# A change to a kernel

A Trainium2 kernel in raw Bass. Each change is traced through the code before it is run; then its result is given, and at the end why.

## The inputs

From the reference program:

~~~python
kernel_name = 'mk_decoder_postln_d4_seqx_r8_6f4fea'
~~~

The reference program's inputs, by name, type and shape:

~~~text
x: float32 [16, 128, 256]
ctx_2048: float32 [16, 128, 256]
mask_BxSxS2_ff0: float32 [16, 128, 128]
L0_attn_Wq: float32 [256, 2048]
L0_attn_Wk: float32 [256, 2048]
L0_attn_Wv: float32 [256, 2048]
L0_attn_Wa: float32 [256, 16]
L0_attn_ba: float32 [16]
L0_attn_Wb: float32 [256, 16]
L0_attn_bb: float32 [16]
L0_attn_Wg: float32 [256, 2048]
L0_attn_Wo: float32 [2048, 256]
L0_attn_qconv_w: float32 [2048, 1, 4]
L0_attn_qconv_b: float32 [2048]
L0_attn_kconv_w: float32 [2048, 1, 4]
L0_attn_kconv_b: float32 [2048]
L0_attn_vconv_w: float32 [2048, 1, 4]
L0_attn_vconv_b: float32 [2048]
L0_attn_ln_g: float32 [128]
L0_attn_ln_b: float32 [128]
L0_xattn_Wq: float32 [256, 256]
L0_xattn_bq: float32 [256]
L0_xattn_Wk: float32 [256, 256]
L0_xattn_bk: float32 [256]
L0_xattn_Wv: float32 [256, 256]
L0_xattn_bv: float32 [256]
L0_ffn_ln_gamma: float32 [256]
L0_ffn_ln_beta: float32 [256]
L0_ffn_spline_bases: float32 [64, 4, 16]
L0_ffn_spline_slopes: float32 [64, 4, 16]
L0_ffn_output_scale: float32 [64]
L1_attn_W_Q: float32 [16, 256, 16]
L1_attn_W_K: float32 [16, 256, 16]
L1_attn_W_V: float32 [16, 256, 16]
L1_attn_W_G: float32 [256, 256]
L1_attn_W_O: float32 [256, 256]
L1_attn_gn_weight: float32 [256]
L1_attn_gn_bias: float32 [256]
L1_xattn_wq: float32 [256, 256]
L1_xattn_bq: float32 [256]
L1_xattn_wkv: float32 [512, 256]
L1_xattn_bkv: float32 [512]
L1_xattn_wp: float32 [256, 256]
L1_xattn_bp: float32 [256]
L1_ffn_wq_gate: int32 [704, 256]
L1_ffn_s_gate: float32 [704]
L1_ffn_wq_up: int32 [704, 256]
L1_ffn_s_up: float32 [704]
L1_ffn_wq_down: int32 [256, 704]
L1_ffn_s_down: float32 [256]
L2_attn_w_q_down: float32 [192, 256]
L2_attn_q_norm_w: float32 [192]
L2_attn_w_q_up: float32 [3072, 192]
L2_attn_w_kv_down: float32 [128, 256]
L2_attn_kv_norm_w: float32 [64]
L2_attn_w_kv_up: float32 [4096, 64]
L2_attn_w_o: float32 [256, 2048]
L2_ffn_W_g: float32 [1024, 256]
L2_ffn_W_u: float32 [1024, 256]
L2_ffn_W_d: float32 [256, 1024]
L3_attn_W_in: float32 [8512, 256]
L3_attn_conv_w: float32 [4352, 1, 4]
L3_attn_conv_b: float32 [4352]
L3_attn_dt_bias: float32 [64]
L3_attn_A_log: float32 [64]
L3_attn_D_param: float32 [64]
L3_attn_norm_w: float32 [4096]
L3_attn_W_out: float32 [256, 4096]
L3_xattn_gamma: float32 []
L3_ffn_W1: float32 [1024, 256]
L3_ffn_B1: float32 [1024]
L3_ffn_W2: float32 [256, 1024]
L3_ffn_B2: float32 [256]
~~~

## The kernel

This version passes the check below. Parts that the changes do not touch are left out, as marked.

~~~python
import math
from contextlib import ExitStack
import numpy as np
import concourse.bass as bass
from concourse import mybir
F32 = mybir.dt.float32
BF16 = mybir.dt.bfloat16
I32 = mybir.dt.int32
ALU = mybir.AluOpType
ACT = mybir.ActivationFunctionType
AX = mybir.AxisListType
NB = 16
T = 128
D = 256
# ... lines 15 to 19 left out
        self.sem, self.base, self.total, self.seen = sem, base, total, 0
    def at(self, n):
        assert 0 < n <= self.total, (n, self.total)
        return self.sem, self.base + n
# ... lines 24 to 29 left out
        self.sem, self.n = sem, 0
# ... lines 31 to 42 left out
class Core:
# ... lines 44 to 55 left out
        self.R = self.at("R", [128, 4, D], F32)
# ... lines 57 to 60 left out
        sem = lambda name: ctx.enter_context(nc.semaphore(name))
# ... lines 62 to 67 left out
        self.own = {e: sem("own_" + e) for e in ("scalar", "vector", "gpsimd")}
        self.room = {}
    def at(self, name, shape, dt, off=None):
        size = int(np.prod(shape[1:])) * (2 if dt == BF16 else 4)
        size = -(-size // 32) * 32
        if off is None:
            if self.low < self.hole[1] and self.low + size > self.hole[0]:
                self.low = self.hole[1]
            off, self.low = self.low, self.low + size
        self.names += 1
        assert off + size <= 229360, (name, off + size)
        return self.nc.alloc_sbuf_tensor_at(f"{name}_{self.names}", list(shape), dt, offset=off)
    def f32(self, name, *shape):
        return self.at(name, [128, *shape], F32)
    def sets(self, n, name, *shape):
        return [self.f32(f"{name}{i}", *shape) for i in range(n)]
    def counter(self, engine, name, total):
        spare = self.spare.setdefault(engine, [])
        sem, base = spare.pop(0) if spare else (self.ctx.enter_context(self.nc.semaphore(f"{engine}_{name}")), 0)
# ... lines 87 to 90 left out
    def bank(self, n):
        return self.ps[:, n, :]
# ... lines 93 to 99 left out
    def store(self, sp):
# ... lines 101 to 104 left out
        sp.wait_ge(self.dma_out, 16 * NB)
# ... lines 106 to 130 left out
    def turn_scalar(self, act, n, g, banks):
        for h in range(2):
# ... lines 133 to 135 left out
            act.copy(out, self.bank(banks[h]).rearrange("p (b c t) -> p b c t", b=2, c=2)).then_inc(*self.xt.up)
    def xt_ready(self, n, g):
        return self.xt.at(8 * n + 2 * g + 2)
    def rsqrt(self, dve, own, x, eps, w, scale=None):
# ... lines 140 to 166 left out
    def norm_vector(self, dve, own, n, g, sums, R=None):
        R = R or self.R
# ... lines 169 to 176 left out
class Stage:
    LOADS, PLACE, REST, EARLY, ASIDE = 1, 0, None, False, {}
    def __init__(self, core, n):
        self.c, self.n, self.signals, self.prev, self.next, core.newest = core, n, {}, core.newest, None, self
# ... lines 181 to 183 left out
        core.low, core.hole = core.free0 + self.PLACE, (0, 0)
# ... lines 185 to 218 left out
class Delta(Stage):
    LOADS = 22
# ... lines 221 to 228 left out
        at, self.first, self.batch = 0, [], []
# ... lines 230 to 235 left out
    def load(self, sp):
# ... lines 237 to 246 left out
        for t in range(-4, self.U + self.LAG):
# ... lines 248 to 264 left out
            if 0 <= n < self.U:
# ... lines 266 to 272 left out
                if n == self.first[m] + self.BATCHES[m] - 1:
# ... lines 274 to 277 left out
                    P = 16 * self.BATCHES[m]
                    sp.dma_start(self.NB[0:P, :, :], self.Nd[m % 2].rearrange("u b k s t -> (u b k) s t")[0:P]).then_inc(self.nb_sem[m % 2], 16)
    def blocks_out(self, sp, m):
        P = 16 * self.BATCHES[m]
# ... lines 282 to 312 left out
        self.KQ, self.E, self.V, self.W = c.sets(2, "dKQ", 4, 2, 128), c.sets(2, "dE", 4, 132), c.sets(2, "dV", 512), c.sets(2, "dW", 512)
        self.G, self.O, self.L, self.GO = c.sets(2, "dG", 512), c.sets(2, "dO", 512), c.f32("dL", 512), c.f32("dGO", 512)
        self.TT, self.T, self.X = c.sets(4, "dTT", 512), c.sets(4, "dT", 4, 64), c.sets(2, "dX", 4, 64)
        self.NB, self.TB, self.TTB, self.tmp = c.f32("dNB", 32, 32), c.f32("dTB", 32, 32), c.f32("dTTB", 32, 32), c.f32("dtmp", 256)
# ... lines 317 to 326 left out
        self.sc, self.vt, self.x32, self.y32, self.x64, self.y64 = t("score", 2 * U), t("v_turned", U), t("x32", U), t("y32", U), t("x64", U), t("y64", U)
        self.wm, self.o, self.ot, self.accd = t("w", U), t("o", U), t("ot", U), t("acc", U)
        self.ck, self.cq, self.cv, self.hk, self.hq, self.hv = s("k0", U), s("q0", U), s("v0", U), s("k_tanh", U), s("q_tanh", U), s("v_tanh", U)
        self.vk, self.xc32, self.yc32, self.xc64, self.yc64 = s("v", U), s("x32", U), s("y32", U), s("x64", U), s("y64", U)
        self.wc, self.on, self.os, self.gt, self.ex = s("w", U), s("o", U), s("o_turned", U), s("gate", U), s("exp", U)
# ... lines 332 to 343 left out
    def tensor(self, pe):
        c, bank, room = self.c, self.c.bank, self.c.room
# ... lines 346 to 359 left out
        room[2] = room[3] = self.cummed.at(1)
        room[4] = self.cols.at(1)
        pe.wait_ge(*self.blank.at(1))
        for step, u, r, g, h in self.order():
# ... lines 364 to 425 left out
            elif step == "vt":
# ... lines 427 to 430 left out
                t.then_inc(*self.vt.up)
# ... lines 432 to 468 left out
    def scalar(self, act, own):
        c, bank, small = self.c, self.c.bank, self.small
# ... lines 471 to 475 left out
        for e, y in both:
            act.wait_ge(*self.abs_.at(e + 1))
            exp = own(act.activation(y, y, ACT.Exp, scale=-1.0))
        for e, y in both:
            act.wait_ge(own.sem, exp - 1 + e)
# ... lines 481 to 483 left out
        for step, u, r, g, h in self.order():
# ... lines 485 to 501 left out
            elif step == "v":
                act.wait_ge(*self.vp.at(u + 1))
                if u:
                    act.wait_ge(*self.vt.at(u))
# ... lines 506 to 514 left out
            elif step == "e":
# ... lines 516 to 522 left out
                e.then_inc(*self.ex.up)
            elif step == "x32":
                act.wait_ge(*self.x32.at(u + 1))
                act.copy(self.X[s][:, :, 0:32], bank(7)[:, 0:128].rearrange("p (b n) -> p b n", b=4)).then_inc(*self.xc32.up)
# ... lines 527 to 533 left out
            elif step == "x64":
                act.wait_ge(*self.x64.at(u + 1))
                act.copy(self.X[s][64:128, :, :], bank(7)[64:128, 0:256].rearrange("p (b n) -> p b n", b=4)).then_inc(*self.xc64.up)
# ... lines 537 to 540 left out
            elif step == "vt":
                act.wait_ge(*self.vt.at(u + 1))
                if u >= 2:
                    act.wait_ge(*self.wm.at(u - 1))
                act.activation(self.V[s][:, :], bank(6), ACT.Copy, scale=0.5).then_inc(*self.vk.up)
            elif step == "w":
# ... lines 547 to 549 left out
                act.copy(self.W[s][:, :], bank(6)).then_inc(*self.wc.up)
# ... lines 551 to 565 left out
    def vector(self, dve, own):
        c, bank, col, small = self.c, self.c.bank, self.col, self.small
        scale = math.log(128.0 ** -1 / 4)
# ... lines 569 to 612 left out
        for step, u, r, g, h in self.order():
# ... lines 614 to 634 left out
            elif step in ("s0", "s1"):
                i = int(step[1])
                dve.wait_ge(*self.sc.at(2 * u + i + 1))
                if i == 0:
                    dve.wait_ge(*self.ex.at(u + 1))
                    dve.wait_ge(*self.blank.at(1))
                    if u >= self.RING:
                        dve.wait_ge(*self.o.at(u - self.RING + 1))
                        m = self.batch[u - self.RING]
                        dve.wait_ge(self.n_sem[m % 2], 64 * sum(self.BATCHES[k] for k in range(m % 2, m + 1, 2)))
# ... lines 645 to 678 left out
    def gpsimd(self, pool, own):
# ... lines 680 to 688 left out
        for m, n in enumerate(self.BATCHES):
            P = 16 * n
            NB, TB, tmp = self.NB[0:P], self.TB[0:P], self.tmp[0:P]
# ... lines 692 to 701 left out
class SelfAttention(Stage):
# ... lines 703 to 713 left out
        self.QK, self.V = c.sets(2, "aQK", 2, 2, 512), c.sets(2, "aV", 4, D)
        self.S, self.P, self.PT, self.m = c.sets(2, "aS", 4, T), c.sets(2, "aP", 4, T), c.sets(2, "aPT", 512), c.sets(2, "am", 12)
        t, s, v = ((lambda name, n, e=e: self.sig(e, name, n)) for e in ("tensor", "scalar", "vector"))
        self.qk, self.vp, self.sc, self.pt, self.o = t("qk", 16), t("v", 8), t("s", 4), t("pt", 4), t("o", 4)
        self.qkc, self.ex, self.ptc = s("qk", 16), s("exp", 4), s("pt", 4)
# ... lines 719 to 724 left out
    def tensor(self, pe):
        c, bank, room = self.c, self.c.bank, self.c.room
        pe.wait_ge(self.dma[0], 64)
        for step, g, s in self.order():
# ... lines 729 to 750 left out
            elif step == "pt":
                pe.wait_ge(*room[7])
                pe.wait_ge(*self.ex.at(g + 1))
# ... lines 754 to 768 left out
    def scalar(self, act, own):
        c, bank = self.c, self.c.bank
        self.before(act)
        act.wait_ge(self.dma[0], 64)
        for step, g, s in self.order():
# ... lines 774 to 779 left out
            elif step == "s":
# ... lines 781 to 786 left out
                e.then_inc(*self.ex.up)
            elif step == "pt":
                act.wait_ge(*self.pt.at(g + 1))
                act.copy(self.PT[s][:, :], bank(7)).then_inc(*self.ptc.up)
            elif step == "close":
                c.turn_scalar(act, self.n, g, (2, 3))
    def vector(self, dve, own):
        c, bank = self.c, self.c.bank
        self.before(dve)
        dve.wait_ge(self.dma[0], 64)
        for step, g, s in self.order():
# ... lines 798 to 809 left out
            elif step == "o":
                dve.wait_ge(*self.ex.at(g + 1))
# ... lines 812 to 818 left out
class Spline(Stage):
    PLACE, REST, EARLY = 100000, 0, True
# ... lines 821 to 835 left out
        self.cs, self.oc, self.m = c.sets(2, "scs", 4, 8), c.sets(2, "soc", 4, 8), c.sets(2, "sm", 32)
# ... lines 837 to 857 left out
        c, bank, room = self.c, self.c.bank, self.c.room
        self.before(pe)
        for step, g, s in self.order():
# ... lines 861 to 885 left out
    def scalar(self, act, own):
        c, bank = self.c, self.c.bank
# ... lines 888 to 890 left out
        for step, g, s in self.order():
# ... lines 892 to 894 left out
            elif step == "oh":
                act.wait_ge(*self.oht.at(g + 1))
                act.copy(self.ohT[s][0:64, :], bank(1 + s)[0:64, :]).then_inc(*self.ohc.up)
# ... lines 898 to 904 left out
    def vector(self, dve, own):
        c, bank, run, BIG = self.c, self.c.bank, self.run, self.BIG
# ... lines 907 to 913 left out
        for step, g, s in self.order():
            bs = blk(g, 4)
            XN, oh, xs, m, sw, st = self.XN[s], self.oh[:, bs, :], self.xs[:, bs, :], self.m[s], self.sw[s], self.s8[s]
            cs, oc, ky, ts, pen = self.cs[s], self.oc[s], self.ky[s], self.ts[s], self.pen[s]
# ... lines 918 to 998 left out
        for step, g, s in self.order():
# ... lines 1000 to 1012 left out
class Retention(Stage):
    PLACE, REST, EARLY = 145440, 0, True
# ... lines 1015 to 1027 left out
        self.QT, self.KT, self.V, self.G = c.sets(2, "rQT", 2, 512), c.sets(2, "rKT", 2, 512), c.sets(2, "rV", 4, 2, D), c.sets(2, "rG", 4, D)
# ... lines 1029 to 1062 left out
        c, bank, room = self.c, self.c.bank, self.c.room
        pe.wait_ge(self.dma[0], 96)
        for step, u, k in self.order():
# ... lines 1066 to 1131 left out
    def scalar(self, act, own):
        c, bank = self.c, self.c.bank
        self.before(act)
        for step, u, k in self.order():
# ... lines 1136 to 1141 left out
            elif step == "o":
                act.wait_ge(*self.o.at(u + 1))
                act.copy(self.Y[s], bank(6)[:, 0:256].rearrange("p (i t) -> p i t", i=2)).then_inc(*self.yc.up)
# ... lines 1145 to 1157 left out
        c, bank = self.c, self.c.bank
# ... lines 1159 to 1162 left out
        for step, u, k in self.order():
# ... lines 1164 to 1219 left out
        for step, u, k in self.order():
# ... lines 1221 to 1229 left out
class Cross(Stage):
    PLACE, REST, EARLY, LOADS = 109056, 0, True, 2
# ... lines 1232 to 1246 left out
        self.QE, self.KE, self.VE, self.O, self.q12 = (c.sets(2, "x" + n, *z) for n, *z in (
            ("QE", 2, 2, 512), ("KE", 2, 2, 512), ("VE", 4, 2, D), ("O", 4, D), ("q12", 12)))
        self.XB, self.XA, self.XT, self.CT, self.OT, self.V = c.f32("xXB", 4, D), c.f32("xXA", 4, D), c.f32("xXT", 2, 512), c.f32("xCT", 2, 512), c.f32("xOT", 2, 512), c.f32("xV", 4, D)
        self.E, self.Y, self.MX, self.rc = c.sets(2, "xE", 4, 4, T), c.sets(2, "xY", 3, T), c.sets(2, "xMX", 2, T), c.sets(2, "xrc", 16)
# ... lines 1251 to 1253 left out
        self.sc, self.sh, self.tr, self.o, self.yt, self.otr, self.wo = (
            t("scores", 16), t("largest", 16), t("turned", 32), t("o", 16), t("y", 16), t("ot", 8), t("wo", 4))
        self.wtc, self.ctc, self.kc, self.vk, self.xtc, self.qc = s("w", 2), s("c", 8), s("k", 8), s("v", 8), s("x", 8), s("q", 8)
        self.ex, self.yc, self.otc = s("exp", 32), s("y", 16), s("ot", 8)
        self.ready, self.wa, self.xa, self.mx, self.xs, self.on, self.oa, self.sum = (
            v("ready", 1), v("w", 1), v("x", 4), v("max", 16), v("shift", 16), v("o", 16), v("oq", 4), v("sum", 4))
# ... lines 1260 to 1288 left out
    def scales(self, dve, own, out, x, s):
        n = x.shape[1]
        am, sc, rc = s[:, 0:n], s[:, n:2 * n], s[:, 2 * n:3 * n]
        dve.wait_ge(own.sem, own(dve.tensor_reduce(am, x, AX.X, ALU.max, apply_absolute_value=True)))
        dve.wait_ge(own.sem, own(dve.tensor_scalar(sc, am, float(np.float32(1.0) / np.float32(127.0)), 1e-8, ALU.mult, ALU.max)))
        dve.wait_ge(own.sem, own(dve.reciprocal(rc, sc)))
# ... lines 1295 to 1304 left out
        c, room = self.c, self.c.room
# ... lines 1306 to 1317 left out
    def tensor(self, pe):
        c, bank, room = self.c, self.c.bank, self.c.room
        self.before(pe)
        pe.wait_ge(self.dma[0], 128)
        for step, u, k in self.order():
# ... lines 1323 to 1373 left out
            elif step == "sh":
# ... lines 1375 to 1378 left out
                t.then_inc(*self.sh.up)
# ... lines 1380 to 1393 left out
            elif step == "o":
                if k == 0:
                    pe.wait_ge(*room[6])
                    pe.wait_ge(*self.ve.at(g + 1))
                    pe.wait_ge(*self.ex.at(2 * u + 2))
                for i in range(2):
                    for e in range(2):
                        for r in range(4):
                            E = self.E[y][:, r, 2 * i + e, :]
# ... lines 1403 to 1433 left out
    def scalar(self, act, own):
        c, bank = self.c, self.c.bank
        self.before(act)
        act.wait_ge(self.dma[0], 128)
        for step, u, k in self.order():
# ... lines 1439 to 1454 left out
            elif step == "v":
# ... lines 1456 to 1458 left out
                act.copy(self.V[:, blk(k, 2), :], bank(k).rearrange("p (b d) -> p b d", b=2)).then_inc(*self.vk.up)
# ... lines 1460 to 1471 left out
            elif step == "t":
# ... lines 1473 to 1477 left out
                a.then_inc(*self.ex.up)
            elif step == "o" and k == 1:
# ... lines 1480 to 1482 left out
                act.copy(self.Y[y][:, :, :], bank(6)[:, 0:384].rearrange("p (i t) -> p i t", i=3)).then_inc(*self.yc.up)
# ... lines 1484 to 1489 left out
    def vector(self, dve, own):
        c, bank = self.c, self.c.bank
        self.before(dve)
        dve.wait_ge(self.dma[0], 128)
        for step, u, k in self.order():
# ... lines 1495 to 1516 left out
            elif step == "s":
                dve.wait_ge(*self.sc.at(u + 1))
                if u >= 2:
                    dve.wait_ge(*self.sh.at(u - 1))
# ... lines 1521 to 1524 left out
            elif step == "sh":
                dve.wait_ge(*self.sh.at(u + 1))
# ... lines 1527 to 1531 left out
            elif step == "y":
# ... lines 1533 to 1535 left out
                dve.wait_ge(own.sem, own(dve.reciprocal(
# ... lines 1537 to 1540 left out
                dve.tensor_tensor(self.O[gs][:, j, :].rearrange("p (h d) -> p h d", d=16), bank(7)[:, 0:256].rearrange("p (h d) -> p h d", d=16),
                                  bc(self.rc[y][:, :], 16, True), ALU.mult).then_inc(*self.on.up)
            elif step == "oq":
                dve.wait_ge(*self.on.at(4 * g + 4))
                self.scales(dve, own, self.O[gs][:, :, :], self.O[gs][:, :, :], self.q12[1]).then_inc(*self.oa.up)
            elif step == "wo":
# ... lines 1547 to 1550 left out
                a.then_inc(*self.sum.up)
                dve.wait_ge(*self.sum.at(g + 1))
                c.norm_vector(dve, own, self.n, g, [0] * 4)
    def gpsimd(self, pool, own):
# ... lines 1555 to 1557 left out
        for step, u, k in self.order():
# ... lines 1559 to 1565 left out
            elif step == "v" and k == 1:
                pool.wait_ge(*self.vk.at(2 * g + 2))
                if g >= 2:
                    pool.wait_ge(*self.o.at(4 * g - 4))
                pool.wait_ge(own.sem, own(pool.tensor_tensor(self.V[:, :, :], self.V[:, :, :], bc(self.bv[:, :], 4), ALU.add)))
# ... lines 1571 to 1576 left out
            elif step == "oq":
                pool.wait_ge(*self.oa.at(g + 1))
                self.rounded(pool, own, self.O[gs][:, :, :], self.q12[1]).then_inc(*self.oq.up)
                if g:
                    pool.wait_ge(*self.sum.at(g))
                pool.tensor_tensor(self.XB[:, :, :], c.X[:, blk(g, 4), :], bc(self.bp[:, :], 4), ALU.add).then_inc(*self.xb.up)
class Gated(Stage):
    PLACE, REST, EARLY = 137248, 0, True
# ... lines 1585 to 1613 left out
        c, bank, room = self.c, self.c.bank, self.c.room
        for step, g, n in self.order():
# ... lines 1616 to 1644 left out
        c, bank = self.c, self.c.bank
        self.before(act)
        act.wait_ge(self.dma[0], 96)
        for step, g, n in self.order():
# ... lines 1649 to 1657 left out
        c, bank = self.c, self.c.bank
# ... lines 1659 to 1662 left out
        for step, g, n in self.order():
# ... lines 1664 to 1685 left out
class Latent(Stage):
    PLACE, REST, EARLY, LOADS = 28800, 0, True, 2
# ... lines 1688 to 1714 left out
        self.up, self.sc, self.pt, self.o, self.acc = t("up", 96), t("s", 64), t("p", 64), t("o", 32), t("acc", 32)
        self.ac, self.bcs, self.sqs, self.kept = s("a", 4), s("b", 4), s("sq", 4), s("kept", 12)
        self.lat, self.ex, self.otc = s("lat", 64), s("exp", 64), s("o", 32)
        self.cn, self.rot, self.kr, self.m2, self.qa = v("cn", 4), v("rot", 8), v("kr", 4), v("m2", 32), v("qa", 64)
        self.mx, self.rc, self.ptc = v("max", 64), v("recip", 64), v("pt", 64)
# ... lines 1720 to 1724 left out
        for step, g in shared(0):
# ... lines 1726 to 1738 left out
    TURNS = ((0, 128), (128, 64), (192, 128))
    def tensor(self, pe):
        c, bank, room = self.c, self.c.bank, self.c.room
        self.before(pe)
        pe.wait_ge(self.dma[1], 112)
        for step, g, u, e in self.order():
# ... lines 1745 to 1771 left out
            elif step in ("tr0", "tr1", "tr2"):
                i = int(step[2])
                lo, n = self.TURNS[i]
# ... lines 1775 to 1798 left out
            elif step == "s":
# ... lines 1800 to 1807 left out
                room[b] = self.ex.at(2 * u + e + 1)
# ... lines 1809 to 1839 left out
    def scalar(self, act, own):
        c, bank = self.c, self.c.bank
# ... lines 1842 to 1844 left out
        for step, g, u, e in self.order():
            s, gs = u % 4, g % 2
            if step == "a":
                n, i = divmod(g, 2)
                rows = 64 if i else 128
                act.wait_ge(*self.am.at(g + 1))
                act.copy(self.q[0:rows, i, 8 * n:8 * n + 8, :].rearrange("p (q e) n -> p q (e n)", e=2)[:, :, 64:192],
# ... lines 1852 to 1869 left out
            elif step in ("tr0", "tr1", "tr2"):
                i = int(step[2])
                n = self.TURNS[i][1]
# ... lines 1873 to 1883 left out
            elif step == "q":
# ... lines 1885 to 1888 left out
                act.copy(self.QA[s][lat, e, :], bank(3)[lat, :]).then_inc(*self.lat.up)
            elif step == "s":
# ... lines 1891 to 1896 left out
                x.then_inc(*self.ex.up)
            elif step == "o":
                act.wait_ge(*self.o.at(u + 1))
                act.copy(self.M2[s][:, :], bank(5)).then_inc(*self.otc.up)
            elif step == "close":
                c.turn_scalar(act, self.n, g, (6, 7))
    def vector(self, dve, own):
        c, bank = self.c, self.c.bank
# ... lines 1905 to 1908 left out
        for step, g, u, e in self.order():
# ... lines 1910 to 1948 left out
            elif step == "s":
# ... lines 1950 to 1953 left out
                dve.wait_ge(*self.ex.at(2 * u + e + 1))
                if u >= 4:
                    dve.wait_ge(*self.pn.at(2 * u - 8 + e + 1))
                dve.reciprocal(me[:, 8:12], me[:, 4:8]).then_inc(*self.rc.up)
# ... lines 1958 to 1962 left out
            elif step == "close":
                dve.wait_ge(*self.acc.at(u + 1))
                sums = [own(dve.tensor_tensor(c.R[:, x, :], bank(x // 2)[:, blk(x % 2, 256)], c.X[:, 4 * g + x, :], ALU.add))
                        for x in range(4)]
                c.norm_vector(dve, own, self.n, g, sums)
    def gpsimd(self, pool, own):
        self.before(pool)
        for step, g, u, e in self.order():
            if step == "s":
                pool.wait_ge(*self.rc.at(2 * u + e + 1))
# ... lines 1973 to 1982 stand in the diff
        self.w2, self.w2b = c.f32("qw2", 8, D), c.at("qw2b", [128, 8, D], BF16)
        self.b1, self.b2 = c.f32("qb1", 1024), c.f32("qb2", D)
        self.g1 = c.f32("qg", 16)
    def load(self, sp):
        i = self.ins
# ... lines 1988 to 1990 left out
    def buffers(self):
        c = self.c
        self.XQ, self.H, self.m = c.sets(2, "qXQ", 4, D), c.sets(4, "qH", 1024), c.sets(2, "qm", 24)
        self.QT = [c.at(f"qQT{i}", [128, 2, 512], BF16) for i in range(2)]
        self.HT = [c.at(f"qHT{i}", [128, 8, 128], BF16) for i in range(2)]
        self.R, self.mg = [c.f32("qR0", 4, D), c.f32("qR1", 4, D)], c.f32("qmg", 2)
        self.flat = [w[:, :, :].rearrange("p c n -> p (c n)") for w in (self.w1, self.w2)]
        self.small = [w[:, :, :].rearrange("p c n -> p (c n)") for w in (self.w1b, self.w2b)]
        t, s, v, p = ((lambda name, n, e=e: self.sig(e, name, n)) for e in ("tensor", "scalar", "vector", "gpsimd"))
        self.wt, self.wb, self.wm, self.ws, self.magic = t("w_turned", 2), t("w_all", 2), v("wmax", 4), v("wscale", 2), v("magic", 1)
        self.wr, self.wc, self.wq = s("w_round", 2), p("w_clip", 2), s("w_cast", 2)
        self.xm, self.xr, self.xc, self.qt, self.qtc, self.xb = v("xmax", 4), s("xround", 4), v("xclip", 4), t("qt", 4), s("qt", 4), p("xb", 4)
# ... lines 2003 to 2017 stand in the diff
            pe.wait_ge(*room[7])
            pe.wait_ge(*self.wm.at(u + 1))
            pe.transpose(bank(7)[0:1, 0:128], self.g1[:, u:u + 1], c.ident[:, :]).then_inc(*self.wt.up)
            pe.wait_ge(*self.wm.at(u + 3))
            pe.matmul(bank(7)[:, 128:129], c.ones[0:1, :], self.g1[0:1, 2 + u:3 + u], start=True, stop=True).then_inc(*self.wb.up)
            room[7] = self.ws.at(u + 1)
        elif step == "xcast":
# ... lines 2025 to 2031 left out
    def tensor(self, pe):
        c, bank, room = self.c, self.c.bank, self.c.room
        for step, u, h in self.order():
            g, b = divmod(u, 4)
# ... lines 2036 to 2045 left out
            elif step == "ht":
# ... lines 2047 to 2051 left out
                t.then_inc(*self.ht.up)
# ... lines 2053 to 2064 left out
    def scalar_step(self, act, step, u):
# ... lines 2066 to 2073 left out
        elif step == "xround":
# ... lines 2075 to 2080 left out
        elif step == "xcast":
# ... lines 2082 to 2085 left out
    def scalar(self, act, own):
        c = self.c
        for step, u, h in self.order():
# ... lines 2089 to 2097 left out
            elif step == "ht":
                act.wait_ge(*self.ht.at(u + 1))
# ... lines 2100 to 2103 left out
    def vector_step(self, dve, own, step, u):
# ... lines 2105 to 2113 left out
        elif step == "wall":
# ... lines 2115 to 2118 left out
            dve.tensor_scalar(g1[:, 8 + u:9 + u], g1[:, 4 + u:5 + u], 1.0 / 16129.0, None, ALU.mult)
            then(dve.reciprocal(g1[:, 6 + u:7 + u], g1[:, 4 + u:5 + u]))
            dve.tensor_scalar(g1[:, 6 + u:7 + u], g1[:, 6 + u:7 + u], 127.0, None, ALU.mult).then_inc(*self.ws.up)
        elif step == "xmax":
            m = self.m[u % 2]
# ... lines 2124 to 2130 stand in the diff
    def rowscale(self, dve, own, largest, to, back, n):
        o = own(dve.reciprocal(to, largest))
        dve.tensor_scalar(back, largest, self.g1[:, 8 + n:9 + n], None, ALU.mult)
        dve.wait_ge(own.sem, o)
        return dve.tensor_scalar(to, to, 127.0, None, ALU.mult)
    def vector(self, dve, own):
        c, bank = self.c, self.c.bank
        for step, u, h in self.order():
            g, b = divmod(u, 4)
            m, H = self.m[g % 2], self.H[u % 4]
            self.vector_step(dve, own, step, u)
            if step == "h":
                dve.wait_ge(*self.xm.at(g + 1))
                dve.wait_ge(*self.hm.at(2 * u + h + 1))
                if u >= 4:
                    dve.wait_ge(*self.ht.at(u - 3))
# ... lines 2147 to 2153 left out
            elif step == "clip":
                dve.wait_ge(*self.rd.at(u + 1))
                dve.tensor_scalar(H[:, :], H[:, :], self.HI, self.LO, ALU.min, ALU.max).then_inc(*self.cl.up)
            elif step == "sum" and b % 2:
                dve.wait_ge(*self.om.at(u + 1))
                dve.wait_ge(*self.xb.at(g + 1))
                for e in range(2):
                    k = b - 1 + e
                    x = dve.scalar_tensor_tensor(out=self.R[g % 2][:, k, :], in0=bank(6 + b // 2)[:, blk(e, 256)], scalar=m[:, 20 + k:21 + k],
                                                 in1=c.X[:, u - 1 + e, :], op0=ALU.mult, op1=ALU.add)
                x.then_inc(*self.sm.up)
            elif step == "norm":
                R = self.R[u % 2]
                dve.wait_ge(*self.sm.at(2 * u + 2))
                c.norm_vector(dve, own, self.n, u, [0] * 4, R)
# ... lines 2169 to 2178 left out
class Channels(Stage):
    PLACE, REST, GAMMA, LOADS, TURNS = 57504, 80000, False, 5, True
    def weights(self):
        c = self.c
        self.ctx, self.par, self.row, self.rp, self.gm = (
            c.f32("hctx", NB, D), c.f32("hpar", 2), c.f32("hrow", 2), c.f32("hrp", 2, 128), c.f32("hgm", 1))
# ... lines 2185 to 2187 left out
    def load(self, sp):
        i = self.ins
        self.may_load(sp)
        ctx = i["ctx_2048"].rearrange("b t d -> t b d")
        part = lambda g: (self.ctx[:, blk(g, 4), :], ctx[:, blk(g, 4), :])
        self.fetch(sp, 0, (self.par[:, :], i["c_par"]), part(0))
        self.fetch(sp, 4, (self.rp[:, :, :], i["c_rowpar"]), (self.gm[:, :], i["h_gamma"]))
        for g in range(1, 4):
# ... lines 2196 to 2226 stand in the diff
        for step, b, k in self.order():
            if step == "aside":
                self.next.tensor_step(pe, b, k)
                continue
            x, y = b % 3, b % 2
            if step == "vt":
# ... lines 2233 to 2238 left out
                room[7] = self.vk.at(b + 1)
            elif step == "s":
# ... lines 2241 to 2245 left out
                for e in range(2):
                    for r in range(4):
                        t = pe.matmul(bank(r)[:, blk(1 - e, 256)], self.XE[x][blk(r, 32), e, blk(k)], self.KE[x][blk(r, 32), e, :],
# ... lines 2249 to 2252 left out
            elif step == "sh":
                pe.wait_ge(*room[7])
                pe.wait_ge(*self.mx.at(2 * b + 2))
                for qt in range(2):
                    t = pe.transpose(bank(7)[:, blk(2 + qt)], self.MX[y][:, qt, :], c.ident[:, :])
                t.then_inc(*self.sh.up)
                room[7] = self.xs.at(b + 1)
            elif step == "t":
                e, rr = divmod(k, 2)
# ... lines 2262 to 2265 left out
                for lt in range(2):
                    for i in range(2):
                        r = blk(2 * rr + i, 32)
                        t = pe.matmul(bank(4 + i)[:, blk(lt, 256)], self.KE[x][r, e, blk(lt)], self.XE[x][r, e, :], start=True, stop=True)
                t.then_inc(*self.tr.up)
                for i in range(2):
                    room[4 + i] = self.ex.at(4 * b + k + 1)
            elif step == "o":
                if k == 0:
                    pe.wait_ge(*room[6])
                    pe.wait_ge(*self.ve.at(b + 1))
                    pe.wait_ge(*self.ex.at(4 * b + 4))
                for e in ((0, 1), (0,), (1,))[k]:
                    for lt in range(2):
                        for r in range(4):
                            w = self.P1[:, e, blk(r, 32)] if k else self.VE[x][:, lt, e, blk(r, 32)]
                            t = pe.matmul(bank(6)[blk(r, 32), blk(min(k, 1), 256)], w, self.E[y][:, 2 * r + e, lt, :], start=e + lt == 0,
# ... lines 2283 to 2289 stand in the diff
            for i in range(8):
                room[i] = c.xt.at(8 * self.n + 16)
    def scalar(self, act, own):
        c, bank = self.c, self.c.bank
        self.before(act)
        for step, b, k in self.order():
            if step == "aside":
# ... lines 2297 to 2299 left out
            if step == "vt":
# ... lines 2301 to 2303 left out
                act.copy(self.V[y][:, :, :], bank(7)[:, 0:256].rearrange("p (n c) -> p n c", n=2)).then_inc(*self.vk.up)
            elif step == "t":
                e, rr = divmod(k, 2)
                act.wait_ge(*self.tr.at(4 * b + k + 1))
                if b >= 2:
                    act.wait_ge(*self.o.at(b - 1))
# ... lines 2310 to 2315 stand in the diff
        c, bank = self.c, self.c.bank
        self.before(dve)
        dve.wait_ge(self.dma[0], 32)
        for e in range(2):
            r = own(dve.tensor_reduce(self.row[:, e:e + 1], c.ident[:, 16 * (1 - e)::32], AX.X, ALU.add))
        for y in range(2):
            r = own(dve.memset(self.MX[y][:, :, :], 0.0))
# ... lines 2323 to 2325 left out
        for step, b, k in self.order():
            if step == "aside":
# ... lines 2328 to 2330 left out
            g, j = divmod(b, 4)
            if step == "s":
                dve.wait_ge(*self.sc.at(2 * b + k + 1))
                if b >= 2 and k == 0:
                    dve.wait_ge(*self.sh.at(b - 1))
                for r in range(4):
                    m = dve.tensor_reduce(self.MX[y][:, k, 32 * r:32 * r + 32:16], bank(r).rearrange("p (e n) -> p e n", e=2), AX.X, ALU.max,
                                          negate=True)
                m.then_inc(*self.mx.up)
            elif step == "sh":
                dve.wait_ge(*self.sh.at(b + 1))
                for e in range(2):
# ... lines 2343 to 2360 stand in the diff
            elif step == "stats":
                dve.wait_ge(*self.sum.at(4 * b + 4))
                last = c.moments(dve, own, [(self.R[b % 2][:, i, :], 0) for i in range(4)], c.st, c.rsq, 1e-5)
            elif step == "scale":
                dve.wait_ge(own.sem, last)
                c.scale_vector(dve, b, self.R[b % 2])
    def gpsimd(self, pool, own):
# ... lines 2368 to 2371 left out
        for step, b, k in self.order():
            if step == "aside":
# ... lines 2374 to 2376 left out
            if step == "vt":
# ... lines 2378 to 2381 left out
                for e in range(2):
                    i = pool.tensor_scalar(self.XE[x][:, e, :], c.X[:, b, :], self.par[:, e:e + 1], 1.0, ALU.mult, ALU.mult)
                i.then_inc(*self.xe.up)
                for e in range(2):
                    i = pool.tensor_scalar(self.KE[x][:, e, :], self.ctx[:, b, :], self.par[:, e:e + 1], self.row[:, e:e + 1], ALU.mult, ALU.add)
                i.then_inc(*self.ke.up)
                pool.wait_ge(*self.vk.at(b + 1))
                if b >= 3:
                    pool.wait_ge(*self.o.at(b - 2))
                for e in range(2):
                    i = pool.tensor_tensor(self.VE[x][:, :, e, :], self.V[b % 2][:, :, :], bc(self.rp[:, e, :], 2), ALU.mult)
                i.then_inc(*self.ve.up)
class ChannelsGamma(Channels):
    PLACE, REST, GAMMA, TURNS = 0, None, True, False
    ASIDE = Quant.BESIDE
    def may_load(self, sp):
        Stage.may_load(self, sp)
class Ternary(Stage):
    PLACE, REST, EARLY = 0, None, True
    def weights(self):
        c = self.c
        self.gu, self.gub = c.f32("tgu", 2, 2, 1024), c.at("tgub", [128, 2, 2, 1024], BF16)
        self.dn = c.f32("tdn", 8, D)
# ... lines 2405 to 2409 left out
    def buffers(self):
        c = self.c
        self.XN, self.s8, self.sw, self.m = (c.sets(2, "t" + n, *z) for n, *z in (("XN", 4, D), ("st", 4, 8), ("sw", 12), ("m", 12)))
        self.QB = [c.at(f"tQB{i}", [128, 4, D], BF16) for i in range(2)]
        self.QT = [c.at(f"tQT{i}", [128, 2, 512], BF16) for i in range(2)]
        self.G, self.PM, self.PT = c.sets(2, "tG", 512), c.sets(2, "tPM", 1024), c.sets(2, "tPT", 8, 128)
        t, s, v = ((lambda name, n, e=e: self.sig(e, name, n)) for e in ("tensor", "scalar", "vector"))
        self.qt, self.gm, self.um, self.pt, self.dw = t("qt", 4), t("g", 32), t("u", 32), t("pt", 32), t("dn", 16)
        self.ws, self.qtc, self.gs, self.pca = s("w", 3), s("qt", 4), s("silu", 32), s("pt", 16)
        self.iv, self.qb, self.pm, self.pcv = v("scale", 4), v("q", 4), v("p", 32), v("pt", 16)
    def order(self):
        yield "prep", 0, 0
        yield "qt", 0, 0
        for t in range(19):
# ... lines 2424 to 2432 left out
            if t % 4 == 2 and t > 4:
                yield "turn", t // 4 - 1, 0
# ... lines 2435 to 2438 left out
    def tensor(self, pe):
        c, bank, room = self.c, self.c.bank, self.c.room
        for step, u, h in self.order():
            g, b = divmod(u, 4)
# ... lines 2443 to 2451 left out
            elif step == "gu":
                pe.wait_ge(*self.qtc.at(g + 1))
                for e in range(2):
# ... lines 2455 to 2459 left out
                    t.then_inc(*(self.um if e else self.gm).up)
# ... lines 2461 to 2479 left out
            elif step == "turn":
# ... lines 2481 to 2483 left out
    def scalar(self, act, own):
# ... lines 2485 to 2490 left out
        for step, u, h in self.order():
            g, b = divmod(u, 4)
            if step == "qt":
# ... lines 2494 to 2496 left out
                act.copy(self.QT[u % 2][:, :, :], bank(4).bitcast(BF16).rearrange("p (i t) -> p i t", i=2)).then_inc(*self.qtc.up)
            elif step == "gu":
                act.wait_ge(*self.gm.at(2 * u + h + 1))
# ... lines 2500 to 2503 left out
            elif step == "pt" and h == 0:
# ... lines 2505 to 2507 left out
                act.copy(self.PT[u % 2][:, 0:4, :].rearrange("p n t -> p (n t)"), bank(4)).then_inc(*self.pca.up)
            elif step == "turn":
                c.turn_scalar(act, self.n, u, (6, 7))
    def vector(self, dve, own):
# ... lines 2512 to 2514 left out
        for step, u, h in self.order():
            g, b = divmod(u, 4)
            if step == "prep":
# ... lines 2518 to 2529 left out
                then(dve.reciprocal(m[:, 8:12], m[:, 0:4]))
                then(dve.tensor_scalar(m[:, 4:8], m[:, 8:12], 127.0, None, ALU.mult))
                dve.reciprocal(m[:, 8:12], m[:, 4:8]).then_inc(*self.iv.up)
# ... lines 2533 to 2552 left out
            elif step == "close":
                dve.wait_ge(*self.dw.at(4 * u + 4))
                sums = [own(dve.tensor_tensor(c.R[:, x, :], bank(6 + x // 2)[:, blk(x % 2, 256)], c.X[:, 4 * u + x, :], ALU.add))
                        for x in range(4)]
                c.norm_vector(dve, own, self.n, u, sums)
class Scan(Stage):
    PLACE, REST, EARLY, LOADS = 71296, 0, True, 3
    def weights(self):
        c = self.c
        self.w, self.wo = c.f32("min", 2, 8512), c.f32("mwo", 32, D)
# ... lines 2563 to 2571 left out
    def buffers(self):
# ... lines 2573 to 2575 left out
        self.spread = c.R[:, :, :].rearrange("p j d -> p (j d)").bitcast(BF16)[:, 0:1536].rearrange("p (g f k r) -> p g f k r", g=2, f=2, k=3)
# ... lines 2577 to 2729 left out
    def scalar(self, act, own):
# ... lines 2731 to 2746 left out
        for step, q, u, g, i in self.order():
            s = q % 4
            if step == "parts":
# ... lines 2750 to 2754 left out
                for n in range(4):
                    gp, f = divmod(n, 2)
                    act.wait_ge(*self.dsp.at(4 * q + n + 1))
                    act.copy(self.S3[:, f, blk(2 * q + gp, 512)], bank(6 + f)).then_inc(*self.split.up)
# ... lines 2759 to 2776 left out
            elif step in ("e0", "e1"):
# ... lines 2778 to 2785 left out
                x.then_inc(*self.ex.up)
# ... lines 2787 to 2791 left out
    def vector(self, dve, own):
# ... lines 2793 to 2832 left out
        for step, q, u, g, i in self.order():
# ... lines 2834 to 2862 left out
            elif step == "e1":
                dve.wait_ge(*self.ex.at(2 * u + 2))
                dve.wait_ge(*self.cb.at(g + 1))
                dve.tensor_tensor(g4(self.E[s][:, 1, :]), g4(self.E[s][:, 1, :]), self.CB[g % 2][:, :, :], ALU.mult).then_inc(*self.m1.up)
# ... lines 2867 to 2895 left out
    def gpsimd(self, pool, own):
# ... lines 2897 to 2917 left out
        for step, q, u, g, i in self.order():
# ... lines 2919 to 2925 left out
            elif step == "e0":
                pool.wait_ge(*self.ex.at(2 * u + 1))
                pool.wait_ge(*self.cb.at(g + 1))
                pool.tensor_tensor(g4(self.E[s][:, 0, :]), g4(self.E[s][:, 0, :]), self.CB[g % 2][:, :, :], ALU.mult).then_inc(*self.m0.up)
# ... lines 2930 to 3096 left out
~~~

## The check

Each version is built for the chip and then run in the instruction-level simulator with its race detector on. The run must end, and the outputs must be finite and agree with the reference within bounds. A version can fail by a data race, a semaphore race, a deadlock, NaN or inf, wrong values, a read of memory that it has not written, or a refusal by the build. The simulator fills memory that was never written with NaN and refuses most reads of bytes that still belong to an earlier tile. The race detector takes semaphore waits and drains, with what follows from them, as order. Queue order serves between TensorE's matmuls and transposes, except in the row-tile case below; on another engine it does not order a compute instruction's write after an earlier compute instruction's read, whatever the distance. It also counts as data races, when nothing orders them, two engines on one PSUM bank and 32-partition quadrant, reads included; two matmuls from different row tiles of one tiling mode into one bank and quadrant; and two Pool instructions in which different Q7 cores both read or both write the same 16 partitions, the cores being counted from each operand's start partition. A wait on an engine's compute instruction covers its earlier compute instructions. Most reads of SBUF or PSUM bytes last written under another tensor's name are refused, padding included.

## Change 1, to the kernel above

~~~diff
--- before.py
+++ after.py
@@ -1973,10 +1973,10 @@
                 P = self.P[u % 4][:, e, :, :]
                 pool.tensor_tensor(P, P, bc(self.m[u % 4][:, e, 8:12], 128, True), ALU.mult).then_inc(*self.pn.up)
 class Quant(Stage):
-    PLACE, REST, EARLY = 143392, 80000, True
+    PLACE, REST, EARLY = 143392, 88416, True
     HI, LO = MAGIC + 127.0, MAGIC - 127.0
     BESIDE = {3: ("wmax", 0), 4: ("wmax", 1), 5: ("wall", 0), 6: ("wall", 1), 7: ("wround", 0), 8: ("wround", 1), 10: ("wcast", 0), 12: ("wcast", 1),
-              13: ("xmax", 0), 14: ("xround", 0), 15: ("xcast", 0)}
+              13: ("xmax", 0), 14: ("xround", 0), 15: ("xclip", 0), 16: ("xcast", 0)}
     def weights(self):
         c = self.c
         self.w1, self.w1b = c.f32("qw1", 2, 1024), c.at("qw1b", [128, 2, 1024], BF16)
@@ -2003,15 +2003,17 @@
         self.hm, self.hs, self.gl, self.mx, self.rd = t("h", 32), v("h", 32), s("gelu", 16), v("max", 16), s("round", 16)
         self.cl, self.ht, self.htc, self.om, self.sm = v("clip", 16), t("ht", 16), s("ht", 16), t("o", 16), v("sum", 8)
     def order(self):
-        for t in range(20):
-            for step, u, h in (("h", t, 0), ("h", t, 1), ("ht", t - 3, 0), ("max", t - 1, 0), ("o", t - 3, 0), ("clip", t - 2, 0), ("sum", t - 4, 0)):
-                if 0 <= u < 16:
+        for t in range(21):
+            g, k = divmod(t, 4)
+            for step, u, h in (("h", t, 0), ("h", t, 1), ("xclip", t, 0), ("ht", t - 3, 0), ("max", t - 1, 0), ("xcast", t, 0), ("o", t - 4, 0),
+                               ("clip", t - 2, 0), ("xmax", t, 0), ("xround", t, 0), ("sum", t - 5, 0)):
+                if step[0] == "x":
+                    if g < 3 and k == {"xmax": 0, "xround": 1, "xclip": 2, "xcast": 2}[step]:
+                        yield step, g + 1, 0
+                elif 0 <= u < 16:
                     yield step, u, h
-            g, k = divmod(t, 4)
-            if g < 3 and k < 3:
-                yield (("xmax", "xround", "xcast")[k], g + 1, 0)
-            if t >= 7 and k == 3:
-                yield "norm", g - 1, 0
+            if t >= 8 and k == 0:
+                yield "norm", g - 2, 0
     def tensor_step(self, pe, step, u):
         c, bank, room = self.c, self.c.bank, self.c.room
         if step == "wall":
@@ -2124,7 +2126,7 @@
             self.x_rows(dve, u)
             then(dve.tensor_reduce(m[:, 0:4], c.X[:, blk(u, 4), :], AX.X, ALU.max, apply_absolute_value=True))
             self.rowscale(dve, own, m[:, 0:4], m[:, 4:8], m[:, 8:12], 0).then_inc(*self.xm.up)
-        elif step == "xround":
+        elif step == "xclip":
             dve.wait_ge(*self.xr.at(u + 1))
             XQ = self.XQ[u % 2][:, :, :]
             dve.tensor_scalar(XQ, XQ, self.HI, self.LO, ALU.min, ALU.max).then_inc(*self.xc.up)
@@ -2196,31 +2198,32 @@
             self.fetch(sp, g, part(g))
     def buffers(self):
         c = self.c
-        self.KE, self.XE, self.VE, self.V, self.MX, self.E, self.rc = (c.sets(n, "h" + m, *z) for n, m, *z in (
-            (3, "KE", 2, D), (3, "XE", 2, D), (3, "VE", 2, 2, 128), (2, "V", 2, 128), (2, "MX", 2, 128), (2, "E", 8, 2, D), (2, "rc", D)))
+        self.KE, self.XE, self.VE, self.V, self.MX, self.E, self.O = (c.sets(n, "h" + m, *z) for n, m, *z in (
+            (3, "KE", 2, D), (3, "XE", 2, D), (3, "VE", 2, 2, 128), (2, "V", 2, 128), (2, "MX", 2, 128), (2, "E", 8, 2, D), (2, "O", 2, D)))
         self.R, self.P1 = [c.R, c.f32("hR", 4, D)], c.f32("hone", 2, 128)
         t, s, v, p = ((lambda name, n, e=e: self.sig(e, name, n)) for e in ("tensor", "scalar", "vector", "gpsimd"))
         self.ct, self.sc, self.sh, self.tr, self.o = t("ctx", 16), t("scores", 32), t("largest", 16), t("turned", 64), t("out", 16)
-        self.vk, self.ex = s("v", 16), s("exp", 64)
+        self.vk, self.ex, self.oc = s("v", 16), s("exp", 64), s("out", 16)
         self.row1, self.mx, self.xs, self.mul, self.sum = v("row", 1), v("max", 32), v("shift", 16), v("mul", 16), v("sum", 16)
         self.xe, self.ke, self.ve = p("xe", 16), p("ke", 16), p("ve", 16)
     def order(self):
         yield "vt", 0, 0
-        for t in range(NB + 4):
-            for step, b, k in (("sh", t - 1, 0), ("s", t, 0), ("rm", t - 3, 0), ("t", t - 1, 0), ("o", t - 2, 0), ("t", t - 1, 1), ("s", t, 1),
-                               ("o", t - 2, 1), ("t", t - 1, 2), ("vt", t + 1, 0), ("o", t - 2, 2), ("t", t - 1, 3), ("rc", t - 2, 0)):
+        for t in range(NB + 3):
+            for step, b, k in (("sh", t - 1, 0), ("s", t, 0), ("mul", t - 3, 0), ("t", t - 1, 0), ("o", t - 2, 0), ("t", t - 1, 1), ("s", t, 1),
+                               ("o", t - 2, 1), ("t", t - 1, 2), ("vt", t + 1, 0), ("o", t - 2, 2), ("t", t - 1, 3)):
                 if 0 <= b < NB:
                     yield step, b, k
                 if step == "t" and k == 1:
-                    for n, first in (("stats", 7), ("scale", 8)):
+                    for n, first in (("stats", 6), ("scale", 7)):
                         if t >= first and (t - first) % 4 == 0:
                             yield n, (t - first) // 4, 0
+                if step == "s" and k == 1 and t in self.ASIDE:
+                    yield "aside", *self.ASIDE[t]
                 if step == "vt" and t >= 8 and t % 4 == 0 and self.TURNS:
                     yield "turn", (t - 8) // 4, 0
-            if t in self.ASIDE:
-                yield "aside", *self.ASIDE[t]
-        for step in ("stats", "scale", "turn")[0:3 if self.TURNS else 2]:
-            yield step, 3, 0
+        yield "scale", 3, 0
+        if self.TURNS:
+            yield "turn", 3, 0
     def tensor(self, pe):
         c, bank, room = self.c, self.c.bank, self.c.room
         self.before(pe)
@@ -2283,7 +2286,7 @@
                                           stop=e + lt == 2)
                 if k == 2:
                     t.then_inc(*self.o.up)
-                    room[6] = self.mul.at(b + 1)
+                    room[6] = self.oc.at(b + 1)
             elif step == "turn":
                 c.turn_tensor(pe, self.n, b, (7, 7))
         if self.TURNS:
@@ -2310,6 +2313,11 @@
                 for i in range(2):
                     a = act.activation(self.E[y][:, 2 * (2 * rr + i) + e, :, :], bank(4 + i).rearrange("p (n q) -> p n q", n=2), ACT.Exp, scale=0.25)
                 a.then_inc(*self.ex.up)
+            elif step == "o" and k == 2:
+                act.wait_ge(*self.o.at(b + 1))
+                if b >= 2:
+                    act.wait_ge(*self.mul.at(b - 1))
+                act.copy(self.O[y][:, :, :], bank(6).rearrange("p (n c) -> p n c", n=2)).then_inc(*self.oc.up)
             elif step == "turn":
                 c.turn_scalar(act, self.n, b, (7, 7))
     def vector(self, dve, own):
@@ -2343,18 +2351,15 @@
                     s = dve.scalar_tensor_tensor(out=self.XE[x][:, e, :], in0=bank(7)[:, 256:512], scalar=self.par[:, 1 - e:2 - e],
                                                  in1=self.XE[x][:, e, :], op0=ALU.mult, op1=ALU.add)
                 s.then_inc(*self.xs.up)
-            elif step == "rc":
-                dve.wait_ge(*self.o.at(b + 1))
-                if b >= 2:
-                    dve.wait_ge(*self.mul.at(b - 1))
-                recip = own(dve.reciprocal(self.rc[y][:, :], bank(6)[:, 256:512]))
-            elif step == "rm":
-                dve.wait_ge(own.sem, recip)
-                p, R = bank(6)[:, 0:256], self.R[g % 2][:, j, :]
+            elif step == "mul":
+                dve.wait_ge(*self.oc.at(b + 1))
+                p, q, R = self.O[y][:, 0, :], self.O[y][:, 1, :], self.R[g % 2][:, j, :]
+                r = own(dve.reciprocal(q, q))
+                dve.wait_ge(own.sem, r)
                 if self.GAMMA:
-                    a = dve.scalar_tensor_tensor(out=R, in0=p, scalar=self.gm[:, 0:1], in1=self.rc[y][:, :], op0=ALU.mult, op1=ALU.mult)
+                    a = dve.scalar_tensor_tensor(out=R, in0=p, scalar=self.gm[:, 0:1], in1=q, op0=ALU.mult, op1=ALU.mult)
                 else:
-                    a = dve.tensor_tensor(R, p, self.rc[y][:, :], ALU.mult)
+                    a = dve.tensor_tensor(R, p, q, ALU.mult)
                 a.then_inc(*self.mul.up)
                 dve.wait_ge(*self.mul.at(b + 1))
                 dve.tensor_tensor(R, R, c.X[:, b, :], ALU.add).then_inc(*self.sum.up)
~~~

### Trace

1. The hunks, in order.
- Quant header: REST 80000 becomes 88416. BESIDE gains ("xclip", 0) at 15, and xcast moves to 16.
- Quant.order: 21 trips. "o" moves to t-4 and "sum" to t-5. The x steps are placed inside the trip, and norm g-2 comes at k == 0.
- Quant.vector_step: the clip of XQ moves from step xround to xclip.
- Channels.buffers: rc (2 x 1024 bytes) becomes O (2 x 2048), and scalar counter oc 16 is new.
- Channels.order: NB + 3 trips, "mul" at t-3, no "rc", stats at 6, scale at 7, aside after ("s", t, 1), and a new tail.
- Channels.tensor: room[6] now waits oc.
- Channels.scalar: step ("o", 2) copies bank 6 to O[y].
- Channels.vector: rc and rm merge into mul, which reads O.

2. Space in ChannelsGamma (PLACE 0, REST None). Printed weights: ctx 16384, par 32, row 32, rp 1024, gm 32, giving 17504. Buffers: KE, XE and VE 18432; V and MX 4096; E 2 x 16384 = 32768; O 4096; R 4096; P1 1024, giving 64512. The sum is 82016, where the old one was 79968 against REST 80000. Quant's buffers are written beside this stage (XQ by xround at t = 14), so REST had to grow, and 88416 clears 82016. Quant's own buffers: XQ 8192, H 16384, m 192, QT 4096, HT 4096, R 8192, mg 32 = 41184, so they end at 129600, under its weights at 143392.

3. Plain Channels: buffers from 80000 now end at 144512 instead of 142464. Does a neighbour's early weight region start between those? Among the printed PLACE values, only Quant's 143392 does, and Quant is the stage beside ChannelsGamma (`ASIDE = Quant.BESIDE`). Retention at 145440 is 928 bytes beyond. The stage sequence is not printed, so nothing more can be drawn from it.

4. Channels.order by hand. t = 3: mul 0. t = 6: mul 3, then stats 0 after ("t", 5, 1), and `sum.at(4)` is met by mul 0 to 3. t = 7: scale 0. t = 8: turn 0. Stats fall at 6, 10, 14, 18. Scale falls at 7, 11, 15 and once in the tail; turns at 8, 12, 16 and in the tail. t = 18 gives mul 15 ahead of stats 3. Each block appears once.

5. Does aside at t = 16 vanish, since ("s", 16, 1) is out of range? The aside test stands outside `if 0 <= b < NB`, so xcast 0 is still yielded.

6. New ScalarE copy. It waits `self.o.at(b + 1)`, and o is incremented on the last matmul of k == 2, so both halves of bank 6 are complete. Shapes: 512 columns as [128, 2, 256] into O [128, 2, 256] F32, legal from PSUM. O[y] was last used by mul b-2. The wait `self.mul.at(b - 1)` counts b-1 muls, the last being b-2, and covers its reciprocal too. For b = 0, 1 the buffer is fresh. The next write of bank 6 waits `room[6] = self.oc.at(b + 1)` at k == 0. VectorE no longer touches bank 6, so no second reader remains there.

7. DVE mul. It waits oc.at(b+1), writes q in place, waits own r, and then multiplies p by q into R. It then waits mul.at(b+1) and adds X. The read after the reciprocal is closed by `dve.wait_ge(own.sem, r)`. Could R[g%2] be overwritten while scale is still reading it? Scale 0 is at t = 7 and mul 8 (g = 2) at t = 11. The wait on r comes after every earlier DVE instruction and so covers scale 0.

8. The dropped DVE wait on o served rc's PSUM read; oc implies it, because the copy itself waits o. The `last` value from stats remains valid: own only rises, and scale waits for at least that value.

9. Is there a cycle? At t, ScalarE waits o(t-2) before ("t", t-1, 3). TensorE issues o(t-2, 2) before that t step, and o needs ex(4(t-2)+4), produced in trip t-1. mul b-2 belongs to DVE trip t-1 and needs oc from ScalarE trip t-2. Each of these edges points backward. With t = 17: o(15, 2), copy; t = 18: mul 15. It ends.

10. Moved aside. At t = 5, wall: TensorE waits room[7] = xs.at(5), which DVE gives in sh 4 ahead of its own aside. The following vt waits ws. Pool reaches its aside before vt(t+1), and no engine's aside input comes from that later vt. At t = 13 to 16: xmax, xround, xclip, xcast, each in a later trip than its producer. Bodies in lines 2025-2031 and 2169-2178 are left out; the printed xclip waits xr.at(u+1).

11. Quant.order. x steps: xmax g+1 at 4g, xround at 4g+1, xclip and xcast at 4g+2. For g = 0 this gives group 1 ready at t = 2, while h of u = 4 needs it at t = 4. The last is group 3 at t = 8 to 10, with h 12 at t = 12. DVE issues xclip before TensorE's xcast is needed, and ScalarE's xround belongs to the preceding trip, so no loop appears.

12. Later o and sum. o(u) at u+4, sum(u) at u+5. For u = 3: o at 7, sum at 8, norm 0 at 8 after it; `sm.at(2)` is met. u = 15: o 19, sum 20, norm 3 at 20. HT[u%2] lives one trip longer: ht(u+2) comes at u+5, after o(u) at u+4, so a wait for o(u) can be met; that wait line itself is left out.

13. Are m's columns overwritten before the delayed sum? Group G's sum b = 3 reads column 23 at 4G+8. xmax of G+2 at 4G+4 writes only 0:12, and max of G+2 begins at 4G+9. R[G%2] is read by norm at 4G+8, and group G+2 writes it from 4G+14. Banks 6 and 7: the sum of b = 1 is at 4G+6 and the next o on bank 6 at 4G+8; bank 7 is drained at 4G+8 and reused at 4G+10. Xcast at 4G+6 comes before o of b = 2, so even a bank 7 turn would fall between uses.

14. Handover: with TURNS False, Quant inherits room[6] = oc.at(16), after the last bank 6 read. oc is declared with 16 and incremented 16 times.

15. No fault follows from the printed lines. The riskiest new access is ScalarE's write into O[y], closed by `act.wait_ge(*self.mul.at(b - 1))`. The remaining risk is in omitted Quant waits and the neighbours of the Channels region. The forecast is a pass.

Verdict before the run: it passes the check (chance of passing: 82 in 100).

### Result

The version passed the check. It also gave the right result on a Trainium2 chip.

## Why change 1 passed

A near version failed with a data race:

~~~text
RaceCondition: Single-core race (core 0)
WRITE(qXQ0_427_475) without proper synchronization with prior op READ(hone_419_467) which is PE instruction #14201, but this WRITE is only synchronized with PE instructions through #14188.
Prior Instruction I-21812 :  PE Matmult out=[dt.float32@ps_set+3328:[[4096, 32], [1, 256]]] in=[dt.float32@hE0_414_462_set+256:[[4096, 128], [1, 256]], dt.float32@hone_419_467_set:[[256, 128], [1, 32]]] start_tensor_calc=False stop_tensor_calc=False tile_size=(128, 32) tile_position=(0, 0) 
[cut]
~~~

From that version to this one:

~~~diff
--- before.py
+++ after.py
@@ -1974,5 +1974,5 @@
                 pool.tensor_tensor(P, P, bc(self.m[u % 4][:, e, 8:12], 128, True), ALU.mult).then_inc(*self.pn.up)
 class Quant(Stage):
-    PLACE, REST, EARLY = 143392, 80000, True
+    PLACE, REST, EARLY = 143392, 88416, True
     HI, LO = MAGIC + 127.0, MAGIC - 127.0
     BESIDE = {3: ("wmax", 0), 4: ("wmax", 1), 5: ("wall", 0), 6: ("wall", 1), 7: ("wround", 0), 8: ("wround", 1), 10: ("wcast", 0), 12: ("wcast", 1),
~~~

The place most easily broken is the memory that `ChannelsGamma` and `Quant` share while `Quant`'s aside steps run inside `ChannelsGamma`'s loop. The change replaces two `rc` buffers of 1024 bytes by two `O` buffers of 2048.

In declaration order from PLACE 0, the printed weights take 17504 bytes and the buffers 64512, so the stage ends at 82016. It ended at 79968 before. The last pieces are `hR`, 76896 to 80992, and `hone` (`P1`), 80992 to 82016.

`PLACE, REST, EARLY = 143392, 88416, True` starts `Quant`'s buffers above all of it. The near version differs only in having 80000 there. Its first buffer `qXQ0` would then span 80000 to 84096, over all of `hone` and the end of `hR`.

The message shows that pair: a write of `qXQ0` against a matmul's read of `hone` into bank 6, the denominator half at column 256. The write was ordered only after PE instructions through #14188, and the read is #14201. In `Channels.order` the "aside" of a trip comes before that trip's ("o", t - 2, 1), and by the message the write's waits stop short of this matmul (the body of `xround` is left out), so separate bytes must do it.

The deciding rule, two accesses to the same bytes, at least one of them a write, need an order, comes from the message; the byte ranges come from the code.

The trace in hindsight. The forecast was right. Step 2 decided it: 82016 recounts exactly, as does the old 79968, and it ties the larger REST to the XQ writes made beside the stage. It did not name `hone` or `hR` as the tensors that 80000 would hit. Steps 3, 10 and 12 left parts to omitted lines: the stage sequence, some cast and aside bodies, and the wait on HT. The passing run settles those doubts for the simulator, and the chip run gave the right result. The `O[y]` write that step 15 ranks riskiest is indeed closed by `act.wait_ge(*self.mul.at(b - 1))`, but the near failure shows that the placement in step 2 was the tighter spot.

To carry over. When a change enlarges a stage's buffers and the next stage's steps already run beside it, add up the first stage's end in bytes and compare it with where the next stage's buffers start; waits made for the dataflow do not protect overlapping placements.
